# A change to a kernel

A Trainium2 kernel in raw Bass. Each change is traced through the code before it is run; then its result is given, and at the end why.

## The inputs

From the reference program:

~~~python
kernel_name = 'mk_xattn_ffn_d2_seqx_r4_b40b0f'
~~~

The reference program's inputs, by name, type and shape:

~~~text
x: float32 [2, 1024, 256]
ctx_1024: float32 [2, 77, 256]
mask_BxS2_bf1: bool [2, 77]
L0_xattn_Wq: float32 [256, 256]
L0_xattn_bq: float32 [256]
L0_xattn_Wk: float32 [256, 256]
L0_xattn_bk: float32 [256]
L0_xattn_Wv: float32 [256, 256]
L0_xattn_bv: float32 [256]
L0_xattn_Wo: float32 [256, 256]
L0_xattn_bo: float32 [256]
L0_xattn_rk_table: float32 [257, 16]
L0_xattn_rv_table: float32 [257, 16]
L0_ffn_router_weight: float32 [8, 256]
L0_ffn_router_bias: float32 [8]
L0_ffn_gate_up_proj: float32 [8, 256, 1024]
L0_ffn_gate_up_bias: float32 [8, 1024]
L0_ffn_down_proj: float32 [8, 512, 256]
L0_ffn_down_bias: float32 [8, 256]
L1_xattn_ln_x_g: float32 [256]
L1_xattn_ln_x_b: float32 [256]
L1_xattn_ln_l_g: float32 [256]
L1_xattn_ln_l_b: float32 [256]
L1_xattn_qn_g: float32 [64]
L1_xattn_kn_g: float32 [64]
L1_xattn_Wq: float32 [256, 1024]
L1_xattn_Wkv: float32 [256, 2048]
L1_xattn_Wout: float32 [1024, 256]
L1_xattn_bout: float32 [256]
L1_ffn_Wg: float32 [256, 8]
L1_ffn_W1: float32 [8, 256, 1024]
L1_ffn_b1: float32 [8, 1024]
L1_ffn_W2: float32 [8, 1024, 256]
L1_ffn_b2: float32 [8, 256]
~~~

## The kernel

This version passes the check below. Parts that the changes do not touch are left out, as marked.

~~~python
from contextlib import ExitStack, contextmanager
import concourse.bass as bass
from concourse import mybir
import numpy as np
F32 = mybir.dt.float32
F32R = mybir.dt.float32r
BF16 = mybir.dt.bfloat16
I32 = mybir.dt.int32
U32 = mybir.dt.uint32
U8 = mybir.dt.uint8
ALU = mybir.AluOpType
ACT = mybir.ActivationFunctionType
AX = mybir.AxisListType
P = 128
BATCH, SEQ, E = 2, 1024, 256
CTX = 77
TOKENS = BATCH * SEQ
TILES = TOKENS // P
EC = E // P
# ... lines 20 to 25 left out
LN_GROUP = 4
# ... lines 27 to 33 left out
BANK = 512
NE = 8
# ... lines 36 to 52 left out
        self.engine, self.sem, self.n = engine, sem, 0
# ... lines 54 to 59 left out
def residual_norm(nc, x, ident_in, xres, ident, xn, xnT, load_rest):
    name = "a0ln"
    with phase(nc) as ctx:
        sb = lambda n, s, d=F32: ctx.enter_context(nc.sbuf_tensor(f"{name}_{n}", s, d))
        sem = lambda n: nc.alloc_semaphore(f"{name}_{n}")
# ... lines 65 to 69 left out
        turned = [ctx.enter_context(nc.psum_tensor(f"{name}_turned{i}", [P, EC, P], F32)) for i in range(4)]
        x_loaded, ident_loaded = [sem(f"x_loaded{g}") for g in range(TILES // LN_GROUP)], sem("ident_loaded")
        stats_done, moments_done, variance_done = sem("stats_done"), sem("moments_done"), sem("variance_done")
        exponent_set, rstd_done, dst_done = sem("exponent_set"), sem("rstd_done"), sem("dst_done")
        turned_done, copied = sem("turned_done"), sem("copied")
        block = ctx.enter_context(nc.Block())
        @block.sync
        def _(sp):
            tiles = x.rearrange("b (t p) e -> p (b t) e", p=P)
            for g in range(TILES // LN_GROUP):
                cols = slice(g * LN_GROUP, (g + 1) * LN_GROUP)
                sp.dma_start(xres[:, cols, :], tiles[:, cols, :]).then_inc(x_loaded[g], 16)
            sp.dma_start(ident[:, :], ident_in).then_inc(ident_loaded, 16)
            load_rest(sp)
        @block.vector
        def _(dve):
            def moments_of(g):
                tiles = range(g * LN_GROUP, (g + 1) * LN_GROUP)
# ... lines 88 to 94 left out
                cols = slice(tiles.start, tiles.stop)
                nc.vector.tensor_scalar(variance[:, cols], moments[:, cols, 1], LN_EPS, None, ALU.add).then_inc(variance_done, 1)
            moments_of(0)
            for g in range(TILES // LN_GROUP):
                if (g + 1) * LN_GROUP < TILES:
                    moments_of(g + 1)
                dve.wait_ge(rstd_done, g + 1)
                for t in range(g * LN_GROUP, (g + 1) * LN_GROUP):
                    nc.vector.tensor_scalar(xn[:, t, :], xres[:, t, :], moments[:, t, 0:1], rstd[:, t:t + 1],
                                            ALU.subtract, ALU.mult).then_inc(dst_done, 1)
        @block.gpsimd
        def _(pool):
            nc.gpsimd.memset(exponent[:, :], -0.5).then_inc(exponent_set, 1)
            pool.wait_ge(exponent_set, 1)
            for g in range(TILES // LN_GROUP):
                pool.wait_ge(variance_done, g + 1)
                cols = slice(g * LN_GROUP, (g + 1) * LN_GROUP)
                nc.gpsimd.tensor_tensor(rstd[:, cols], variance[:, cols], exponent[:, cols], ALU.pow).then_inc(rstd_done, 1)
        @block.tensor
        def _(pe):
            pe.wait_ge(ident_loaded, 16)
            for t in range(TILES):
                pe.wait_ge(dst_done, t + 1)
                if t >= 4:
                    pe.wait_ge(copied, t - 3)
                for c in range(EC):
                    ins = nc.tensor.transpose(turned[t % 4][:, c, :], xn[:, t, c * P:(c + 1) * P], ident[:, :])
                ins.then_inc(turned_done, 1)
        @block.scalar
        def _(act):
            for t in range(TILES):
                act.wait_ge(turned_done, t + 1)
                nc.scalar.activation(xnT[:, :, t * P:(t + 1) * P], turned[t % 4][:, :, :], ACT.Copy).then_inc(copied, 1)
class Context:
    def __init__(self, nc, ctx):
        sb = lambda n, s, d=F32: ctx.enter_context(nc.sbuf_tensor(f"a1_{n}", s, d))
# ... lines 131 to 137 left out
class ContextPrelude:
    def __init__(self, nc, ctx, I, C, ident):
        self.nc, self.I, self.C, self.ident = nc, I, C, ident
        sb = lambda n, s, d=F32: ctx.enter_context(nc.sbuf_tensor(f"a1n_{n}", s, d))
        sem = lambda n: nc.alloc_semaphore(f"a1n_{n}")
# ... lines 143 to 148 left out
        self.pc = ctx.enter_context(nc.psum_tensor("a1_pc", [P, EC, BATCH, 128], F32))
# ... lines 150 to 152 left out
    def sync(self, sp):
# ... lines 154 to 158 left out
        sp.dma_start(self.mask[:, :, :].rearrange("p b k -> p (b k)"),
                     I["mask"].to_broadcast([P, BATCH * CTX])).then_inc(self.loaded, 16)
# ... lines 161 to 185 left out
    def tensor(self, pe):
        pe.wait_ge(self.cn_done, BATCH)
        for b in range(BATCH):
            for e in range(EC):
                ins = self.nc.tensor.transpose(self.pc[:, e, b, 0:CTX], self.cn[:, b, e * P:(e + 1) * P], self.ident[0:CTX, 0:CTX])
# ... lines 191 to 197 left out
def layer0_attention(nc, I, xres, ident, C, router, norms):
    with phase(nc) as ctx:
        sb = lambda n, s, d=F32: ctx.enter_context(nc.sbuf_tensor(f"a0_{n}", s, d))
        sem = lambda n: nc.alloc_semaphore(f"a0_{n}")
# ... lines 202 to 215 left out
        with ExitStack() as c2:
            sb2 = lambda n, s, d=F32: c2.enter_context(nc.sbuf_tensor(f"a0p_{n}", s, d))
            sem2 = lambda n: nc.alloc_semaphore(f"a0p_{n}")
            xn = sb2("xn", [P, TILES, E])
            xnT = sb2("xnT", [P, EC, TOKENS])
# ... lines 221 to 230 left out
            def load_rest(sp):
# ... lines 232 to 236 left out
                sp.dma_start(bv[:, :], I["L0_xattn_bv"].to_broadcast([CTX, E])).then_inc(loaded, 16)
                sp.dma_start(rv0[:, :], I["rv_far"].to_broadcast([CTX, E])).then_inc(loaded, 16)
                sp.dma_start(bo[:, :], I["L0_xattn_bo"].to_broadcast([P, E])).then_inc(loaded, 16)
                sp.dma_start(mask[:, :], I["head_mask"]).then_inc(loaded, 16)
                sp.dma_start(relk[:, :, :], I["rel_k"]).then_inc(loaded, 16)
            residual_norm(nc, I["x"], I["ident"], xres, ident, xn, xnT, load_rest)
            pq = [c2.enter_context(nc.psum_tensor(f"a0_pq{i}", [P, BANK], F32)) for i in range(4)]
            pk = c2.enter_context(nc.psum_tensor("a0_pk", [P, EC, BATCH * CTX], F32))
            pv = c2.enter_context(nc.psum_tensor("a0_pv", [CTX, BATCH, E], F32))
            context = ContextPrelude(nc, c2, I, C, ident)
# ... lines 247 to 267 left out
            def _(pe):
# ... lines 269 to 279 left out
                for g in range(EC):
                    for n in range(TOKENS // BANK):
                        i = g * (TOKENS // BANK) + n
                        if i >= 4:
                            pe.wait_ge(q_out, i - 3)
                        for c in range(EC):
                            ins = nc.tensor.matmul(pq[i % 4][:, :], W["Wq"][:, c, g * P:(g + 1) * P],
                                                   xnT[:, c, n * BANK:(n + 1) * BANK], start=c == 0, stop=c == EC - 1)
# ... lines 288 to 290 left out
            def _(act):
# ... lines 292 to 296 left out
                for g in range(EC):
                    for n in range(TOKENS // BANK):
                        i = g * (TOKENS // BANK) + n
                        act.wait_ge(q_done, i + 1)
                        nc.scalar.activation(QT[:, g, n * BANK:(n + 1) * BANK], pq[i % 4][:, :], ACT.Identity,
# ... lines 302 to 304 left out
            def _(dve):
# ... lines 306 to 310 left out
                for i in range(NEAR):
                    s.mark(nc.vector.tensor_tensor(
                        rblock[:, i, :, :], relk[:, i, :].unsqueeze(1).to_broadcast([P, GROUP, BAND]),
                        mask[:, :].unsqueeze(2).to_broadcast([P, GROUP, BAND]), ALU.mult))
# ... lines 315 to 327 left out
                for far in range(2):
                    for b in range(BATCH):
                        for g in range(HEAD_GROUPS):
                            nc.vector.tensor_tensor(
                                kblock[:, far, b, g, :, :],
                                kT[:, far, g, b * CTX:(b + 1) * CTX].unsqueeze(1).to_broadcast([P, GROUP, CTX]),
                                mask[:, :].unsqueeze(2).to_broadcast([P, GROUP, CTX]), ALU.mult)
# ... lines 335 to 363 left out
        ps = ctx.enter_context(nc.psum_tensor("a0_ps", [P, SB, BANK], F32))
        pt = [ctx.enter_context(nc.psum_tensor(f"a0_pt{i}", [P, TURN, P], F32)) for i in range(2)]
        po = ctx.enter_context(nc.psum_tensor("a0_po", [P, H0, V0], F32))
        py = ctx.enter_context(nc.psum_tensor("a0_py", [P, BANK], F32))
# ... lines 368 to 438 left out
        def _(pe):
# ... lines 440 to 444 left out
            def bands(k):
                n, half = divmod(k, 2)
                t = near_tiles[n]
                banks_read(scored)
                for j in range(SB):
                    if k:
                        pe.wait_ge(d_out, SB * (k - 1) + j + 1)
                    g, h = divmod((half * SB + j) * DHEADS, GROUP)
# ... lines 453 to 455 left out
            def scores(i):
# ... lines 457 to 459 left out
                for j in range(SB):
                    if banded:
                        pe.wait_ge(d_out, SB * (banded - 1) + j + 1)
                    g, h = divmod(j * GB, GROUP)
# ... lines 464 to 466 left out
            def turn(n):
                i, r, blocks = ROUNDS[n]
                t = value_order[i]
                if r == 0:
                    pe.wait_ge(p_done, soft_order.index(t) + 1)
                if n >= 2:
                    pe.wait_ge(t_out, n - 1)
                if is_band(blocks) and not is_band(ROUNDS[n - 1][2]):
                    pe.wait_ge(p_back[near_tiles.index(t)], 16)
                for j, block_ in enumerate(blocks):
                    if t not in near_tiles:
                        ins = nc.tensor.transpose(pt[n % 2][:, j, :], prob[:, prob_slot[t], block_ * P:(block_ + 1) * P], ident[:, :])
                        continue
                    h, c = block_
                    if c is None:
                        ins = nc.tensor.transpose(pt[n % 2][0:CTX, j, :], near_prob[:, near_tiles.index(t), :, h], ident[:, :])
                    else:
                        rows = slice(c * (BAND // 2), (c + 1) * (BAND // 2))
                        ins = nc.tensor.transpose(pt[n % 2][0:BAND // 2, j, :],
                                                  band_prob[:, near_tiles.index(t) % 2, rows, h], ident[:, :])
                ins.then_inc(t_done, 1)
            def weigh(n):
# ... lines 489 to 494 left out
                for j, block_ in enumerate(blocks):
# ... lines 496 to 503 left out
                    else:
                        g, m = divmod(h, GROUP)
# ... lines 506 to 510 left out
            def turn_outputs(i):
# ... lines 512 to 514 left out
                for c in range(EC):
                    ins = nc.tensor.transpose(py[:, c * P:(c + 1) * P],
                                              O[:, c * GROUP:(c + 1) * GROUP, :].rearrange("p h d -> p (h d)"), ident[:, :])
# ... lines 518 to 531 left out
            turn(0)
            pe.wait_ge(v_placed, 16 * len(PLACES[1::2]))
            pe.wait_ge(v_set, 16 * len(PLACES[::2]))
            for n, (i, r, blocks) in enumerate(ROUNDS):
                if n + 1 < len(ROUNDS):
                    turn(n + 1)
# ... lines 538 to 553 left out
        def _(act):
            def copy_bands(k):
                n, half = divmod(k, 2)
                if half == 0 and n >= 2:
                    act.wait_ge(d_stored[n % 2], 16 * (n // 2))
                for j in range(SB):
                    act.wait_ge(d_done, SB * k + j + 1)
                    h = (half * SB + j) * DHEADS
                    nc.scalar.activation(dist[:, n % 2, :, h:h + DHEADS].rearrange("p j h -> p h j"),
                                         ps[:, j, 0:DHEADS * BAND].rearrange("p (h j) -> p h j", h=DHEADS),
                                         ACT.Copy).then_inc(d_out, 1)
# ... lines 565 to 583 left out
            for n, (i, r, blocks) in enumerate(ROUNDS):
# ... lines 585 to 588 left out
                nc.scalar.activation(probT[0:rows, n % 2, 0:k, :], pt[n % 2][0:rows, 0:k, :], ACT.Copy).then_inc(t_out, 1)
                if r == 2:
                    if i:
# ... lines 592 to 594 left out
                        nc.scalar.activation(OT[:, :, :], py[:, 0:E].rearrange("p (c n) -> p c n", c=EC),
                                             ACT.Copy).then_inc(ot_out, 1)
# ... lines 597 to 603 left out
            nc.scalar.activation(OT[:, :, :], py[:, 0:E].rearrange("p (c n) -> p c n", c=EC), ACT.Copy).then_inc(ot_out, 1)
        @block.vector
        def _(dve):
            s = Steps(dve, step)
            nc.vector.memset(prob[:, :, H0 * CTX:], 0.0).then_inc(padded, 1)
            def shift(i):
# ... lines 610 to 625 left out
                nc.vector.tensor_tensor(
                    shifted[:, :, :].rearrange("p (b h) k -> p b h k", b=SB), src,
                    peak[:, i % 2, :].rearrange("p (b h) -> p b h", b=SB).unsqueeze(3).to_broadcast([P, SB, GB, CTX]),
                    ALU.subtract).then_inc(s_shift, 1)
            def normalise(i):
# ... lines 631 to 634 left out
                nc.vector.tensor_tensor(O[:, :, :], po[:, :, 0:D0],
                                        rsum[:, :].unsqueeze(2).to_broadcast([P, H0, D0]), ALU.mult).then_inc(o_out, 1)
# ... lines 637 to 655 left out
class RouterConstants:
    def __init__(self, nc, ctx, I):
        self.I = I
        sb = lambda n, s, d=F32: ctx.enter_context(nc.sbuf_tensor(f"router_{n}", s, d))
        self.Wr, self.br = [sb(f"Wr{i}", [P, EC, NE]) for i in range(2)], sb("br", [P, NE])
        self.iota, self.lane, self.before = sb("iota", [P, P]), sb("lane", [P, 2]), sb("before", [P, P])
        self.loaded = (nc.alloc_semaphore("router_loaded"), 96)
    def load(self, sp):
        I = self.I
        for dst, src in ((self.Wr[0][:, :, :], I["L0_router"].rearrange("(c p) n -> p c n", p=P)),
                         (self.Wr[1][:, :, :], I["L1_router"].rearrange("(c p) n -> p c n", p=P)),
                         (self.br[:, :], I["L0_ffn_router_bias"].to_broadcast([P, NE])),
                         (self.iota[:, :], I["iota"].to_broadcast([P, P])), (self.lane[:, :], I["lane"]), (self.before[:, :], I["before"])):
            sp.dma_start(dst, src).then_inc(self.loaded[0], 16)
class Norms:
    def __init__(self, nc, ctx, name, xres, order):
        self.nc, self.xres, self.order = nc, xres, order
        sb = lambda n, s, d=F32: ctx.enter_context(nc.sbuf_tensor(f"{name}_{n}", s, d))
        sem = lambda n: nc.alloc_semaphore(f"{name}_{n}")
# ... lines 675 to 678 left out
    def follow(self, dve, k, finished):
# ... lines 680 to 686 left out
        if k >= 6 and (k - 2) % LN_GROUP == 0:
            dve.wait_ge(self.moments_done, k - 2)
            cols = slice(k - 2 - LN_GROUP, k - 2)
            v.tensor_scalar(self.variance[:, cols], self.moments[:, cols, 1], LN_EPS, None, ALU.add).then_inc(self.variance_done, 1)
# ... lines 691 to 693 left out
    def gpsimd(self, pool):
# ... lines 695 to 697 left out
        for g in range(TILES // LN_GROUP):
            pool.wait_ge(self.variance_done, g + 1)
            cols = slice(g * LN_GROUP, (g + 1) * LN_GROUP)
            g_.tensor_tensor(self.rstd[:, cols], self.variance[:, cols], self.exponent[:, cols], ALU.pow).then_inc(self.rstd_done, 1)
    def normalise(self, dve, t, out):
        k = self.order.index(t)
        dve.wait_ge(self.rstd_done, k // LN_GROUP + 1)
# ... lines 705 to 708 left out
        sb = lambda n, s, d=F32: ctx.enter_context(nc.sbuf_tensor(f"{name}_{n}", s, d))
# ... lines 710 to 725 left out
        else:
            s.mark(v.tensor_tensor(self.rank[:, :, :], self.rank[:, :, :], self.M[:, :, :], ALU.mult))
            s.after(v.tensor_tensor(second, second, first, ALU.mult))
            s.mark(v.tensor_reduce(self.rk[:, :], self.rank[:, :, :], AX.X, ALU.add))
            s.after(v.scalar_tensor_tensor(total, first, 1e-9, second, ALU.add, ALU.add))
            s.mark(v.tensor_scalar(self.keep[:, :], self.rk[:, :], float(CAPACITY), None, ALU.is_lt))
            s.after(v.reciprocal(total, total))
            s.mark(v.tensor_tensor(gates[:, 0, :], first, total, ALU.mult))
            s.after(v.tensor_tensor(gates[:, 1, :], second, total, ALU.mult))
            g = gates[:, :, :].rearrange("p k t -> p (k t)")
            s.after(v.tensor_tensor(g, g, self.keep[:, :], ALU.mult))
def front(nc, name, layer, norms, xn, xnT, ident, lists, weights, router, xn_rows, rows_stored, load_weights):
    with phase(nc) as ctx:
        sb = lambda n, s, d=F32: ctx.enter_context(nc.sbuf_tensor(f"{name}_{n}", s, d))
        sem = lambda n: nc.alloc_semaphore(f"{name}_{n}")
# ... lines 741 to 748 stand in the diff
        rows_iota = sb("rows_iota", [P, P, HALF_SLOTS], BF16)
        logits = sb("logits", [P, TILES, NE])
        top = sb("top", [P, TILES, 8])
        topi = sb("topi", [P, TILES, 8], U32)
        pick = sb("pick", [P, TOPK, TILES])
        less = sb("less", [P, TILES, NE])
        gap = sb("gap", [P, TILES])
        M, rank = weights.M, weights.rank
        scan = [sb(f"scan{i}", [P, PAD + SLOT_COLS + 1, NE]) for i in range(2)]
        base = [sb(f"base{i}", [P, NE // 2 + NE + 1]) for i in range(2)]
        placed = sb("placed", [P, SLOT_COLS, NE])
        need = sb("need", [P, NE], I32)
        needb = sb("needb", [P, NE], I32)
        pos = sb("pos", [P, SLOT_COLS])
        posi = sb("posi", [P, SLOT_COLS], I32)
        part = sb("part", [P, 2, SLOT_COLS], I32)
        partf = sb("partf", [P, 2, SLOT_COLS], BF16)
        row1h = lists["row1h"]
        blk1h = sb("blk1h", [P, SLOT_COLS, 3, BLOCKS], BF16)
        wrap = sb("wrap", [P, BLOCKS])
# ... lines 769 to 778 stand in the diff
            sem(n) for n in ("logits_done", "logits_read", "iota_done", "masks_done", "counts_done", "hot_done", "inverse_done"))
        block = ctx.enter_context(nc.Block())
        @block.sync
        def _(sp):
            load_weights(sp, 0)
            for t in range(TILES):
                sp.wait_ge(dst_done, t + 1)
                sp.dma_start(xn_rows[t * P:(t + 1) * P, :], xn[:, t, :]).then_inc(rows_stored, 16)
            load_weights(sp, 1)
# ... lines 788 to 815 stand in the diff
                ins = nc.tensor.matmul(counts_at[:, k * NE:], ones[:, :], m[:, 0:(SLOT_COLS - k) * NE], start=k == 0, stop=k == WINDOW - 1)
            ins.then_inc(counts_done, 1)
            nc.tensor.matmul(pp[:, :], earlier[:, :], m, start=True, stop=True).then_inc(counts_done, 1)
            for s in range(SLOT_COLS):
                half, k = divmod(s, HALF_SLOTS)
                if k == 0:
                    pe.wait_ge(hot_done, half + 1)
                ins = nc.tensor.matmul(pinv[:, :, :], row1h[:, half, :, k], blk1h[:, s, :, :],
                                       start=s == 0, stop=s == SLOT_COLS - 1)
            ins.then_inc(inverse_done, 1)
        @block.scalar
        def _(act):
            def constant(k):
# ... lines 829 to 842 stand in the diff
            act.wait_ge(exps, 2)
        @block.vector
        def _(dve):
            s = Steps(dve, step)
            v = nc.vector
            def choose(g):
# ... lines 849 to 860 stand in the diff
                dve.wait_ge(step, s.n)
                for t in range(cols.start, cols.stop):
                    s.mark(v.max_index(topi[:, t, :], top[:, t, :], logits[:, t, :]))
                dve.wait_ge(step, s.n)
                s.after(v.tensor_copy(pick[:, :, cols], topi[:, cols, 0:TOPK].rearrange("p t k -> p k t")))
                v.tensor_tensor(M[:, :, :].rearrange("p (k t) e -> p k t e", k=TOPK)[:, :, cols, :],
                                iota[:, 0:NE].unsqueeze(1).unsqueeze(1).to_broadcast([P, TOPK, LN_GROUP, NE]),
                                pick[:, :, cols].unsqueeze(3).to_broadcast([P, TOPK, LN_GROUP, NE]), ALU.is_equal).then_inc(masks_done, 1)
            for g in range(TILES // LN_GROUP):
                for t in range(g * LN_GROUP, (g + 1) * LN_GROUP):
                    norms.normalise(dve, t, xn[:, t, :]).then_inc(dst_done, 1)
                if g == 1:
                    s.mark(v.memset(ones[:, :], 1.0))
# ... lines 874 to 881 stand in the diff
            v.tensor_tensor(gap[:, :], top[:, :, 1], top[:, :, 0], ALU.subtract).then_inc(shifted, 1)
            s.mark(v.tensor_scalar(weights.unused[:, :], iota[:, 0:BLOCKS], float(P), lane[:, 1:2], ALU.mult, ALU.add))
            end = PAD + SLOT_COLS + 1
            dve.wait_ge(counts_done, 1)
            counts = counts_at.rearrange("p (s e) -> p s e", e=NE)
            s.after(v.tensor_copy(scan[0][:, PAD + 1:, :], counts))
            src, k = 0, WINDOW
            while k < SLOT_COLS:
                a, b = scan[src], scan[1 - src]
                s.after(v.tensor_tensor(b[:, PAD + 1:, :], a[:, PAD + 1:, :], a[:, PAD + 1 - k:end - k, :], ALU.add))
                src, k = 1 - src, 2 * k
            counted = scan[src][:, PAD:, :]
            dve.wait_ge(counts_done, 2)
            s.mark(v.tensor_scalar(need[:, :], counted[:, SLOT_COLS, :], float(P - 1), None, ALU.add))
            v.tensor_tensor(rank[:, :, :], pp[:, :].rearrange("p (s e) -> p s e", e=NE), counted[:, 0:SLOT_COLS, :], ALU.add)
            dve.wait_ge(step, s.n)
# ... lines 898 to 906 left out
            s.after(v.scalar_tensor_tensor(placed[:, :, :], start.unsqueeze(1).to_broadcast([P, SLOT_COLS, NE]), float(P),
# ... lines 908 to 914 left out
            dve.wait_ge(iota_done, 5)
            for half in range(2):
                slots = slice(half * HALF_SLOTS, (half + 1) * HALF_SLOTS)
                blocks, shape = blk1h[:, slots], [P, HALF_SLOTS, BLOCKS]
                s.after(v.tensor_tensor(blocks[:, :, 2, :], iota[:, 0:BLOCKS].unsqueeze(1).to_broadcast(shape),
                                        partf[:, 1, slots].unsqueeze(2).to_broadcast(shape), ALU.is_equal))
                s.mark(v.tensor_scalar(blocks[:, :, 1, :], blocks[:, :, 2, :], lane[:, 0:1], None, ALU.mult))
                s.mark(v.tensor_tensor(blocks[:, :, 0, :], blocks[:, :, 2, :], iota[:, slots].unsqueeze(2).to_broadcast(shape), ALU.mult))
                v.tensor_tensor(row1h[:, half, :, :], rows_iota[:, :, :],
                                partf[:, 0, slots].unsqueeze(1).to_broadcast([P, P, HALF_SLOTS]), ALU.is_equal).then_inc(hot_done, 1)
            s.after(v.tensor_tensor(cmp[:, :, :], iota[:, 0:BLOCKS].unsqueeze(2).to_broadcast([P, BLOCKS, NE]),
                                    start.unsqueeze(1).to_broadcast([P, BLOCKS, NE]), ALU.is_ge))
# ... lines 927 to 934 left out
def experts(nc, name, layer, ident, lists, xn_rows, y_rows, up, down, bup, bdown, up_ready, down_ready, load_rest, ff, weights, follow):
# ... lines 936 to 940 left out
    with phase(nc) as ctx:
        sb = lambda n, s, d=F32: ctx.enter_context(nc.sbuf_tensor(f"{name}_{n}", s, d))
        sem = lambda n: nc.alloc_semaphore(f"{name}_{n}")
        ps = lambda n, s: ctx.enter_context(nc.psum_tensor(f"{name}_{n}", s, F32))
# ... lines 945 to 951 left out
        pxT = ps("pxT", [P, BANK])
        ph = ps("ph", [P, 2, UP])
        py = [ps(f"py{i}", [P, BANK]) for i in range(2)]
# ... lines 955 to 959 left out
        after = follow(ctx, h)
# ... lines 961 to 996 left out
        def _(pe):
            def turn_x(b, r):
                pe.wait_ge(gathered[r], (b - r) * (16 // GATHERS) + 16)
                reached(pe, xT_out, b)
                for c in range(EC):
                    ins = nc.tensor.transpose(pxT[:, c * P:(c + 1) * P], xg[:, r, c * P:(c + 1) * P], ident[:, :])
                ins.then_inc(xT_done, 1)
            def body(s, r):
# ... lines 1005 to 1009 left out
                if within(s):
# ... lines 1011 to 1013 left out
                    for k in range(UP // P):
                        cols = slice(k * P, (k + 1) * P)
                        for c in range(EC):
                            ins = nc.tensor.matmul(ph[:, q, cols], w[:, q, c, cols], xT[:, c, :], start=c == 0, stop=c == EC - 1)
# ... lines 1018 to 1032 left out
        def _(act):
            def copy_x(b):
                act.wait_ge(xT_done, b + 1)
                reached(act, h_done, b)
                nc.scalar.activation(xT[:, :, :], pxT[:, 0:E].rearrange("p (c n) -> p c n", c=EC), ACT.Copy).then_inc(xT_out, 1)
            def copy_w(b, q):
                e = act.value_load(lists["expert"][0:1, bass.ds(b, 1)], min_val=0, max_val=NE - 1)
                reached(act, h_done, b - 1)
                nc.scalar.activation(w[:, q, :, :].rearrange("p c n -> p (c n)"),
                                     up[:, bass.ds(e, 1), :, :].rearrange("p a c n -> p (a c n)"), ACT.Copy).then_inc(w_out, 1)
# ... lines 1043 to 1062 left out
        def _(dve):
# ... lines 1064 to 1066 left out
            def body(s, r):
# ... lines 1068 to 1070 left out
                if within(s):
# ... lines 1072 to 1074 left out
                    v.tensor_tensor(h[:, q, :].rearrange("p (k n) -> p k n", n=P), ph[:, q, :].rearrange("p (k n) -> p k n", n=P),
                                    bup[:, bass.ds(e, 1), :].rearrange("p a k -> p (a k)").unsqueeze(2).to_broadcast([P, UP // P, P]),
# ... lines 1077 to 1142 left out
class Bridge(Combine):
    def __init__(self, nc, ctx, gates, y_rows, xres, ident, C, latT, rows, banks):
# ... lines 1145 to 1147 left out
        self.ident, self.C, self.latT = ident, C, latT
        sb = lambda n, s, d=F32: ctx.enter_context(nc.sbuf_tensor(f"{name}_{n}", s, d))
        sem = lambda n: nc.alloc_semaphore(f"{name}_{n}")
# ... lines 1151 to 1154 left out
        self.turned = [banks[i // 2][:, i % 2 * BANK:i % 2 * BANK + E].rearrange("p (c n) -> p c n", c=EC) for i in range(4)]
        self.stats_done, self.moments_done, self.variance_done, self.exponent_set, self.rstd_done = (
            sem(n) for n in ("stats_done", "moments_done", "variance_done", "exponent_set", "rstd_done"))
        self.lat_done, self.turned_done, self.copied, self.stood_in = (
            sem(n) for n in ("lat_done", "turned_done", "copied", "stood_in"))
# ... lines 1160 to 1164 left out
    def copy(self, act, tiles):
        for t in tiles:
            act.wait_ge(self.turned_done, t + 1)
            for c in range(EC):
                ins = self.nc.scalar.activation(self.latT[:, c, t * P:(t + 1) * P], self.turned[t % 4][:, c, :], ACT.Identity,
                                                bias=self.C.lnb[:, c:c + 1], scale=self.C.lng[:, c:c + 1])
            ins.then_inc(self.copied, 1)
    def turn(self, pe, tiles):
        for t in tiles:
            pe.wait_ge(self.lat_done, t + 1)
            if t >= 4:
                pe.wait_ge(self.copied, t - 3)
            for c in range(EC):
                ins = self.nc.tensor.transpose(self.turned[t % 4][:, c, :], self.lat[t % 4][:, c * P:(c + 1) * P], self.ident[:, :])
            ins.then_inc(self.turned_done, 1)
    def power(self, pool, g):
        pool.wait_ge(self.variance_done, g + 1)
        cols = slice(g * LN_GROUP, (g + 1) * LN_GROUP)
        self.nc.gpsimd.tensor_tensor(self.rstd[:, cols], self.variance[:, cols], self.exponent[:, cols], ALU.pow).then_inc(self.rstd_done, 1)
    def fill(self, pool, b):
        g_ = self.nc.gpsimd
        pool.wait_ge(self.copied, b * (TILES // BATCH) + 1)
        x = self.C.ctxT[:, :, b * CTX:(b + 1) * CTX]
        first = self.latT[:, :, b * SEQ:b * SEQ + 1].to_broadcast([P, EC, CTX])
        g_.tensor_tensor(x, x, self.C.maskf[:, b, :].unsqueeze(1).to_broadcast([P, EC, CTX]), ALU.mult).then_inc(self.stood_in, 1)
        g_.tensor_tensor(self.stand_in[:, :, :], first, self.C.maskn[:, b, :].unsqueeze(1).to_broadcast([P, EC, CTX]),
# ... lines 1191 to 1193 left out
    def combine(self, dve, t):
# ... lines 1195 to 1200 left out
        if t % LN_GROUP == LN_GROUP - 1:
            dve.wait_ge(self.moments_done, t + 1)
            cols = slice(t + 1 - LN_GROUP, t + 1)
            v.tensor_scalar(self.variance[:, cols], self.moments[:, cols, 1], 1.0 + LN_EPS, LN_EPS * LN_EPS,
                            ALU.mult, ALU.add).then_inc(self.variance_done, 1)
    def normalise(self, dve, t):
        dve.wait_ge(self.rstd_done, t // LN_GROUP + 1)
        if t >= 4:
            dve.wait_ge(self.turned_done, t - 3)
        self.nc.vector.tensor_scalar(self.lat[t % 4], self.xres[:, t, :], self.moments[:, t, 0:1], self.rstd[:, t:t + 1],
                                     ALU.subtract, ALU.mult).then_inc(self.lat_done, 1)
def mixture(nc, I, norms, ident, layer, gates, y_rows, router, follow, xnT=None):
# ... lines 1213 to 1219 left out
    with phase(nc) as ctx:
        with ExitStack() as c2:
            sb = lambda n, s, d=F32: c2.enter_context(nc.sbuf_tensor(f"{name}_{n}", s, d))
            sem = lambda n: nc.alloc_semaphore(f"{name}_{n}")
# ... lines 1224 to 1232 left out
            xn = down[:, NE - lent:, :, :].rearrange("p e f n -> p (e f) n")
            if xnT is None:
                xnT = down[:, NE - 2 * lent:NE - lent, :, :].rearrange("p e f n -> p (e f n)").rearrange("p (c t) -> p c t", c=EC)
# ... lines 1236 to 1246 left out
            def load_rest(sp):
                sp.dma_start(bdown[:, :, :].rearrange("p e n -> p (e n)"),
                             I[wbdown].to_broadcast([P, NE * E])).then_inc(down_loaded, 16)
                load_down(sp, range(NE - lent, NE))
            front(nc, f"{name}r", layer, norms, xn, xnT, ident, lists, weights, router, xn_rows, rows_stored, load_weights)
            experts(nc, f"{name}e", layer, ident, lists, xn_rows, y_rows, up, down, bup, bdown,
                    (up_loaded, 16 * (NE + 1)), (down_loaded, 16 * (NE + 1)), load_rest, ff, weights,
                    lambda ctx, h: follow(ctx, f"{name}c", h))
class Pair:
    def __init__(self, g, b, hp, parity):
        self.g, self.b, self.hp, self.parity = g, b, hp, parity
    def previous(self):
        if isinstance(self.g, int):
            return Pair(self.g - 1, *divmod(self.g - 1, PAIRS), 1 - self.parity) if self.g else None
        return Pair(self.g - 1, self.b, self.hp - 1, 1 - self.parity)
    def next(self):
        if isinstance(self.g, int):
            return Pair(self.g + 1, *divmod(self.g + 1, PAIRS), 1 - self.parity) if self.g + 1 < BATCH * PAIRS else None
# ... lines 1265 to 1270 left out
PIECES = ["Ka", "Kb", "c", "Qa", "Qb", "V0", "Kta", "V1", "Ktb", "Qta", "Ktc", "V2", "Qtb", "V3"]
# ... lines 1272 to 1294 left out
def layer1_attention(nc, I, xres, ident, C, latT, W, w_loaded, gates, y_rows, norms):
    with phase(nc) as outer:
# ... lines 1297 to 1300 left out
        sb = lambda n, s, d=F32: attn.enter_context(nc.sbuf_tensor(f"a1_{n}", s, d))
        sem = lambda n: nc.alloc_semaphore(f"a1_{n}")
# ... lines 1303 to 1316 left out
        qgam = sb("qgam", [P, 2, BANK])
# ... lines 1318 to 1327 left out
        slot = [attn.enter_context(nc.psum_tensor(f"a1_slot{i}", [P, 3 * BANK], F32)) for i in range(2)]
        side = attn.enter_context(nc.psum_tensor("a1_side", [P, BANK], F32))
        po = attn.enter_context(nc.psum_tensor("a1_po", [P, BANK], F32))
        po_t = po[:, 0:2 * P]
        sums, py = slot[0][:, 3 * BANK - 2 * P:], slot[1][:, 3 * BANK - E:]
# ... lines 1333 to 1337 left out
        exped, turned, probT_act, probT_dve, row_summed, inverted, widened, r_turned, r_out = (
            sem(n) for n in ("exped", "turned", "probT_act", "probT_dve", "row_summed", "inverted", "widened", "r_turned", "r_out"))
        weighed, normalised, y_done, added, based = (sem(n) for n in ("weighed", "normalised", "y_done", "added", "based"))
        k_spread, q_spread = sem("k_spread"), [sem(f"q_spread{k}") for k in range(2)]
        bridge = Bridge(nc, attn, gates, y_rows, xres, ident, C, latT, probT, slot)
        NSET = 3
        def two_banks(x):
            return x[:, 0:2 * BANK].rearrange("p (n k) -> p n k", n=2)[:, :, 0:CUT]
# ... lines 1346 to 1349 left out
        def _(sp):
# ... lines 1351 to 1356 left out
            sp.dma_start(bout[:, :], I["L1_xattn_bout"].to_broadcast([P, E])).then_inc(w_out_loaded, 16)
            def spread_keys(pair, step):
                lo = {"Kta": 0, "Ktb": BANK, "Ktc": SEQ}[step]
                hi = min(lo + BANK, KEYS)
# ... lines 1361 to 1365 left out
            def spread_queries(pair, k):
                sp.wait_ge(qlow, pair.g * 2 + (k + 1))
                for h in range(2):
                    for part in range(2):
                        sp.dma_start(QHL[part * D1:(part + 1) * D1, pair.parity, h, k * BANK:(k + 1) * BANK].bitcast(F32),
                                     QT[h * D1:(h + 1) * D1, part, k * BANK:(k + 1) * BANK].bitcast(F32)).then_inc(q_spread[k], 16)
# ... lines 1372 to 1384 left out
        def _(pool):
# ... lines 1386 to 1396 left out
            def lengths(pair):
                n = pair.g
                for j, (nat, var, inv, step) in enumerate(((knat, kvar, kinv, "c"), (qnat, qvar, qinv, "Qb"))):
# ... lines 1400 to 1413 left out
                    g_.tensor_tensor(x, x, inv[:, :].unsqueeze(2).to_broadcast([P, 2 * tiles, D1]), ALU.mult).then_inc(scaled, 1)
            def split(pair, first):
                n = pair.g
                for k, step in enumerate(QUERY_TURNS):
                    cols = slice(k * BANK, (k + 1) * BANK)
# ... lines 1419 to 1421 left out
                    g_.tensor_tensor(QT[:, 0, cols], qgam[:, k, :], one[:, :].to_broadcast([P, BANK]), ALU.mult).then_inc(qhigh, 1)
                    pool.wait_ge(qhigh, n * 2 + (k + 1))
                    g_.tensor_tensor(QT[:, 1, cols], qgam[:, k, :], QT[:, 0, cols], ALU.subtract).then_inc(qlow, 1)
# ... lines 1425 to 1439 left out
            g_.tensor_tensor(xres[:, :, :], xres[:, :, :], bout[:, :].unsqueeze(1).to_broadcast([P, TILES, E]),
# ... lines 1441 to 1447 left out
        def _(pe):
# ... lines 1449 to 1453 left out
            def piece(pair, step):
                k = PIECES.index(step)
                if k or not (isinstance(pair.g, int) and pair.g == 0):
                    before = PIECES[k - 1]
                    owner = pair if k else Pair(pair.g - 1, 0, 0, 0)
                    if before in COPIED:
                        pe.wait_ge(act_freed, count(owner, before, COPIED))
                    else:
                        pe.wait_ge(dve_freed, count(owner, before, SPLIT))
# ... lines 1463 to 1477 left out
                else:
                    pe.wait_ge(scaled, pair.g * 2 + (1 if step[0] == "K" else 2))
                    nat = knat if step[0] == "K" else qnat
                    if step == "Ktc":
                        ins = t_.transpose(side[:, 0:CTX], nat[0:CTX, S, :], ident[0:CTX, 0:CTX])
                    else:
                        for j in range(HALF):
                            ins = t_.transpose(side[:, j * P:(j + 1) * P], nat[:, lo + j, :], ident[:, :])
                ins.then_inc(filled, 1)
            def score(pair, u):
# ... lines 1488 to 1494 left out
                for i, lo, hi in ((2, 2 * CUT, W2), (0, 0, CUT), (1, CUT, 2 * CUT)):
                    for part in range(2):
                        ins = t_.matmul(out[:, i * BANK:i * BANK + hi - lo], q, KHL[:, pair.parity, h, part, lo:hi],
                                        start=part == 0, stop=part == 1)
                    ins.then_inc(bank_filled, 1)
            def turn(pair, u):
                out = slot[u % 2]
                t_.transpose(out[0:CTX, SEQ:SEQ + P], prob[:, u % 2, SEQ:KEYS], ident[:, :]).then_inc(turned, 1)
                for j in range(S):
                    ins = t_.transpose(out[:, j * P:(j + 1) * P], prob[:, u % 2, j * P:(j + 1) * P], ident[:, :])
                    if j % HALF == HALF - 1:
                        ins.then_inc(turned, 1)
# ... lines 1507 to 1521 left out
            def turn_sums(pair, gi):
                pe.wait_ge(widened, pair.g * GROUPS + (gi + 1))
                for t in range(2):
                    ins = t_.transpose(sums[:, t * P:(t + 1) * P],
                                       rwide[:, t, :, :].rearrange("p h d -> p (h d)"), ident[:, :])
# ... lines 1527 to 1533 left out
            for step in PIECES:
                if step in TILES_BEFORE:
                    bridge.turn(pe, TILES_BEFORE[step])
                    if step[0] == "K" and len(step) == 2:
                        pe.wait_ge(bridge.copied, TILES_BEFORE[step].stop)
                piece(start, step)
            bridge.turn(pe, LAST_TILES)
            pe.wait_ge(bridge.copied, TILES)
# ... lines 1542 to 1545 left out
            def body(pair):
                after = pair.next()
                for u in range(0, UNITS, 2):
# ... lines 1549 to 1552 left out
                    turn(pair, u)
# ... lines 1554 to 1556 left out
                    turn(pair, u + 1)
# ... lines 1558 to 1580 left out
        def _(act):
            a_ = nc.scalar
            def piece(pair, step):
# ... lines 1584 to 1592 left out
                if step in QUERY_TURNS:
# ... lines 1594 to 1596 left out
                    a_.activation(qgam[:, k, :], side[:, :], ACT.Copy, scale=gamma[:, 0:1]).then_inc(act_freed, 1)
                elif step in ("Ka", "Kb", "Qa", "Qb"):
                    a_.activation((K if step[0] == "K" else Q)[:, lo:lo + HALF], half, ACT.Copy).then_inc(act_freed, 1)
                elif step == "c":
                    a_.activation(K[0:CTX, S], half[0:CTX, 0], ACT.Copy)
                    a_.activation(Vp[0:CTX, S], half[0:CTX, 1], ACT.Identity,
                                  scale=valid[:, pair.b:pair.b + 1]).then_inc(act_freed, 1)
                elif step[0] == "V":
                    lo = 2 * int(step[1])
                    a_.activation(Vp[:, lo:lo + 2], half[:, 0:2], ACT.Copy).then_inc(act_freed, 1)
                else:
                    if step == "Kta" and not first:
                        act.wait_ge(k_spread, pair.g * 192)
                    lo = {"Kta": 0, "Ktb": BANK, "Ktc": SEQ}[step]
                    hi = min(lo + BANK, KEYS)
                    a_.activation(KT[:, 0, lo:hi], side[:, 0:hi - lo], ACT.Copy).then_inc(high, 1)
            def exponentials(pair, u):
# ... lines 1614 to 1617 left out
                a_.activation(prob[:, u % 2, 2 * CUT:], slot[u % 2][:, 2 * BANK:2 * BANK + REST], ACT.Exp, bias=bias).then_inc(exped, 1)
            def copy_rest(pair, u):
# ... lines 1620 to 1624 left out
                act.wait_ge(turned, (pair.g * UNITS + u) * 3 + 3)
                t, h = tile_head(u)
                a_.activation(probT[:, u // 4 % 2, HALF:KT_TILES, h, u % 2 * P:(u % 2 + 1) * P],
                              slot[u % 2][:, HALF * P:KT_TILES * P].rearrange("p (t q) -> p t q", q=P), ACT.Copy).then_inc(probT_act, 1)
            start = Pair(0, 0, 0, 0)
            for step in PIECES:
                if step in TILES_BEFORE:
                    bridge.copy(act, TILES_BEFORE[step])
                piece(start, step)
            bridge.copy(act, LAST_TILES)
# ... lines 1635 to 1652 left out
        def _(dve):
# ... lines 1654 to 1658 left out
            for i in range(2):
                v.memset(slot[i][:, 2 * BANK:], 0.0).then_inc(padded, 1)
            def peak(pair, u):
# ... lines 1662 to 1664 left out
                v.tensor_reduce(part[:, 2:3], slot[u % 2][:, 2 * BANK:2 * BANK + REST], AX.X, ALU.max).then_inc(part_peaked, 1)
# ... lines 1666 to 1669 left out
            def piece(pair, step):
                if step in SPLIT:
                    dve.wait_ge(high, count(pair, step, SPLIT))
                    lo = {"Kta": 0, "Ktb": BANK, "Ktc": SEQ}[step]
                    hi = min(lo + BANK, KEYS)
# ... lines 1675 to 1680 left out
            def copy_first(pair, u):
                dve.wait_ge(turned, (pair.g * UNITS + u) * 3 + 2)
# ... lines 1683 to 1693 left out
            def invert(pair, gi):
# ... lines 1695 to 1698 left out
                v.tensor_copy(rwide[:, :, :, :], r.unsqueeze(3).to_broadcast([P, 2, 2, D1])).then_inc(widened, 1)
# ... lines 1700 to 1706 left out
            def finished(k):
                b, t = divmod(k, S)
# ... lines 1709 to 1725 left out
            def scale(pair, j):
# ... lines 1727 to 1729 left out
                v.tensor_tensor(x, x, inv[:, :].unsqueeze(2).to_broadcast([P, 2 * nat.shape[1], D1]), ALU.mult).then_inc(scaled, 1)
# ... lines 1731 to 1757 left out
            def body(pair):
                after = pair.next()
                for u in range(0, UNITS, 2):
# ... lines 1761 to 1767 left out
                    if u % 4 == 2 and one_before[0]:
                        dve.wait_ge(turned, (pair.g * UNITS + u) * 3 + 1)
                        copy_sums(*one_before)
                    copy_first(pair, u)
                    if two_before[0]:
                        if isinstance(pair.g, int) and pair.g == 0 and u == 8:
                            dve.wait_ge(based, 1)
                        dve.wait_ge(turned, (pair.g * UNITS + u + 1) * 3 + 1)
# ... lines 1776 to 1798 left out
def lay_out(inputs):
    a = {n: np.asarray(v) for n, v in inputs.items()}
    out = {"x": a["x"], "ident": np.eye(P, dtype=np.float32)}
# ... lines 1802 to 1815 left out
    out["before"] = np.triu(np.ones((P, P), np.float32), 1)
# ... lines 1817 to 1838 left out
def program(nc, I, out):
    with ExitStack() as ctx:
        xres = ctx.enter_context(nc.sbuf_tensor("xres", [P, TILES, E], F32))
        ident = ctx.enter_context(nc.sbuf_tensor("ident", [P, P], F32))
# ... lines 1843 to 1846 left out
        with ExitStack() as first:
            C = Context(nc, first)
            first_norms = Norms(nc, first, "m0n", xres, None)
            layer0_attention(nc, I, xres, ident, C, router, first_norms)
            with phase(nc) as inner:
# ... lines 1852 to 1854 left out
                mixture(nc, I, first_norms, ident, 0, gates, y_rows[0], router, lambda ctx, name, h: Prefetch(W, w_loaded, I), latT)
                layer1_attention(nc, I, xres, ident, C, latT, W, w_loaded, gates, y_rows[0], last_norms)
        mixture(nc, I, last_norms, ident, 1, gates, y_rows[1], router,
# ... lines 1858 to 1869 left out
~~~

## The check

Each version is built for the chip and then run in the instruction-level simulator with its race detector on. The run must end, and the outputs must be finite and agree with the reference within bounds. A version can fail by a data race, a semaphore race, a deadlock, NaN or inf, wrong values, a read of memory that it has not written, or a refusal by the build. The simulator fills memory that was never written with NaN and refuses most reads of bytes that still belong to an earlier tile.

## Change 1, to the kernel above

~~~diff
--- before.py
+++ after.py
@@ -741,8 +741,10 @@
         Wr, br, iota, lane, before, constants_loaded = router.Wr[layer], router.br, router.iota, router.lane, router.before, router.loaded
         HALF_SLOTS = SLOT_COLS // 2
         PAD = SLOT_COLS // 2
-        turned = [ctx.enter_context(nc.psum_tensor(f"{name}_turned{i}", [P, EC, P], F32)) for i in range(4)]
-        dst_done = sem("dst_done")
+        turned = [ctx.enter_context(nc.psum_tensor(f"{name}_turned{i}", [P, 2, EC, P], F32)) for i in range(3)]
+        across = [ctx.enter_context(nc.psum_tensor(f"{name}_across{i}", [NE, BANK], F32)) for i in range(2)]
+        logitsT = sb("logitsT", [NE, 2, BANK])
+        dst_done, across_done, across_copied = sem("dst_done"), sem("across_done"), sem("across_copied")
         turned_done, copied = sem("turned_done"), sem("copied")
         ones = sb("ones", [P, P], BF16)
         earlier = sb("earlier", [P, P], BF16)
@@ -769,10 +771,10 @@
         cmp = sb("cmp", [P, BLOCKS, NE])
         own = sb("own", [P, BLOCKS])
         low = sb("low", [P, BLOCKS])
-        pl = [ctx.enter_context(nc.psum_tensor(f"{name}_pl{i}", [P, LN_GROUP, BANK // LN_GROUP], F32)) for i in range(2)]
+        pl = ctx.enter_context(nc.psum_tensor(f"{name}_pl", [P, TILES, NE], F32))
         pp = ctx.enter_context(nc.psum_tensor(f"{name}_pp", [P, SLOT_COLS * NE], F32))
         WINDOW = 4
-        counts_at = turned[0][:, :, :].rearrange("p c n -> p (c n)")
+        counts_at = turned[0][:, 0].rearrange("p c n -> p (c n)")
         pinv = ctx.enter_context(nc.psum_tensor(f"{name}_pinv", [P, 3, BLOCKS], F32))
         step, shifted, exps = sem("step"), sem("shifted"), sem("exps")
         logits_done, logits_read, iota_done, masks_done, counts_done, hot_done, inverse_done = (
@@ -788,28 +790,45 @@
             sp.wait_ge(rows_stored, 16 * TILES)
         @block.tensor
         def _(pe):
-            def logits_of(t):
-                g, k = divmod(t, LN_GROUP)
-                pe.wait_ge(copied, t + 1)
-                if k == 0 and g >= 2:
-                    pe.wait_ge(logits_read, g - 1)
+            def turn(h):
+                pe.wait_ge(dst_done, 2 * h + 2)
+                if h >= 3:
+                    pe.wait_ge(copied, h - 2)
+                for k in range(2):
+                    for c in range(EC):
+                        ins = nc.tensor.transpose(turned[h % 3][:, k, c, :], xn[:, 2 * h + k, c * P:(c + 1) * P], ident[:, :])
+                ins.then_inc(turned_done, 1)
+            def logits_across(g):
+                pe.wait_ge(copied, 2 * g + 2)
+                if g == 0:
+                    pe.wait_ge(*constants_loaded)
+                if g >= 2:
+                    pe.wait_ge(across_copied, g - 1)
                 for c in range(EC):
-                    ins = nc.tensor.matmul(pl[g % 2][:, k, 0:NE], xnT[:, c, t * P:(t + 1) * P], Wr[:, c, :],
+                    ins = nc.tensor.matmul(across[g % 2][:, :], Wr[:, c, :], xnT[:, c, g * BANK:(g + 1) * BANK],
                                            start=c == 0, stop=c == EC - 1)
+                ins.then_inc(across_done, 1)
+            def logits_back(g):
+                pe.wait_ge(across_copied, g + 1)
+                if g:
+                    pe.wait_ge(logits_read, g)
+                for k in range(LN_GROUP):
+                    ins = nc.tensor.transpose(pl[:, g * LN_GROUP + k, :], logitsT[:, g % 2, k * P:(k + 1) * P], ident[0:NE, 0:NE])
                 ins.then_inc(logits_done, 1)
-            for t in range(TILES):
-                pe.wait_ge(dst_done, t + 1)
-                if t >= 4:
-                    pe.wait_ge(copied, t - 3)
-                for c in range(EC):
-                    ins = nc.tensor.transpose(turned[t % 4][:, c, :], xn[:, t, c * P:(c + 1) * P], ident[:, :])
-                ins.then_inc(turned_done, 1)
-                if t == 2:
-                    pe.wait_ge(*constants_loaded)
-                if t >= 2:
-                    logits_of(t - 2)
-            logits_of(TILES - 2)
-            logits_of(TILES - 1)
+            for h in range(4):
+                turn(h)
+            logits_across(0)
+            turn(4)
+            turn(5)
+            logits_across(1)
+            logits_back(0)
+            turn(6)
+            turn(7)
+            logits_across(2)
+            logits_back(1)
+            logits_across(3)
+            logits_back(2)
+            logits_back(3)
             pe.wait_ge(masks_done, TILES // LN_GROUP)
             m = M[:, :, :].rearrange("p s e -> p (s e)")
             for k in range(WINDOW):
@@ -829,14 +848,31 @@
                 rows = slice(k * P // 4, (k + 1) * P // 4)
                 nc.scalar.activation(rows_iota[:, rows, :], iota[:, rows].unsqueeze(2).to_broadcast([P, P // 4, HALF_SLOTS]),
                                      ACT.Copy).then_inc(iota_done, 1)
-            for t in range(TILES):
-                act.wait_ge(turned_done, t + 1)
-                nc.scalar.activation(xnT[:, :, t * P:(t + 1) * P], turned[t % 4][:, :, :], ACT.Copy).then_inc(copied, 1)
-                if t == 4:
-                    act.wait_ge(*constants_loaded)
-                    nc.scalar.activation(earlier[:, :], before[:, :], ACT.Copy).then_inc(iota_done, 1)
-                if 5 <= t < 9:
-                    constant(t - 5)
+            def copy(h):
+                act.wait_ge(turned_done, h + 1)
+                nc.scalar.activation(xnT[:, :, 2 * h * P:(2 * h + 2) * P].rearrange("p c (k n) -> p k c n", k=2), turned[h % 3][:, :, :, :],
+                                     ACT.Copy).then_inc(copied, 1)
+            def copy_logits(g):
+                act.wait_ge(across_done, g + 1)
+                if g >= 2:
+                    act.wait_ge(logits_done, g - 1)
+                nc.scalar.activation(logitsT[:, g % 2, :], across[g % 2][:, :], ACT.Copy).then_inc(across_copied, 1)
+            for h in range(4):
+                copy(h)
+            act.wait_ge(*constants_loaded)
+            nc.scalar.activation(earlier[:, :], before[:, :], ACT.Copy).then_inc(iota_done, 1)
+            copy_logits(0)
+            copy(4)
+            constant(0)
+            copy(5)
+            copy_logits(1)
+            constant(1)
+            copy(6)
+            copy(7)
+            copy_logits(2)
+            constant(2)
+            copy_logits(3)
+            constant(3)
             act.wait_ge(shifted, 2)
             nc.scalar.activation(weights.ex[:, :, :], less[:, :, :], ACT.Exp).then_inc(exps, 1)
             nc.scalar.activation(weights.second[:, :], gap[:, :], ACT.Exp).then_inc(exps, 1)
@@ -849,12 +885,12 @@
                 cols = slice(g * LN_GROUP, (g + 1) * LN_GROUP)
                 if g == 0:
                     dve.wait_ge(*constants_loaded)
-                dve.wait_ge(logits_done, cols.stop)
+                dve.wait_ge(logits_done, g + 1)
                 if layer == 0:
-                    v.tensor_tensor(logits[:, cols, :], pl[g % 2][:, :, 0:NE], br[:, :].unsqueeze(1).to_broadcast([P, LN_GROUP, NE]),
+                    v.tensor_tensor(logits[:, cols, :], pl[:, cols, :], br[:, :].unsqueeze(1).to_broadcast([P, LN_GROUP, NE]),
                                     ALU.add).then_inc(logits_read, 1)
                 else:
-                    v.tensor_copy(logits[:, cols, :], pl[g % 2][:, :, 0:NE]).then_inc(logits_read, 1)
+                    v.tensor_copy(logits[:, cols, :], pl[:, cols, :]).then_inc(logits_read, 1)
                 dve.wait_ge(logits_read, g + 1)
                 for t in range(cols.start, cols.stop):
                     s.mark(v.max(top[:, t, :], logits[:, t, :]))
@@ -874,8 +910,9 @@
                     for i in range(2):
                         s.mark(v.memset(scan[i][:, 0:PAD + 1, :], 0.0))
                         s.mark(v.memset(base[i][:, 0:NE // 2 + 1], 0.0))
-                if g:
-                    choose(g - 1)
+                if g >= 2:
+                    choose(g - 2)
+            choose(TILES // LN_GROUP - 2)
             choose(TILES // LN_GROUP - 1)
             v.tensor_tensor(less[:, :, :], logits[:, :, :], top[:, :, 0:1].to_broadcast([P, TILES, NE]),
                             ALU.subtract).then_inc(shifted, 1)
~~~

### Trace

1. The diff, hunk by hunk.
 - PSUM and semaphores: `turned` becomes three `[P, 2, EC, P]` tensors. `across` (two of `[NE, BANK]`), SBUF `logitsT` `[NE, 2, BANK]`, `across_done` and `across_copied` are new.
 - `pl` becomes one `[P, TILES, NE]`, and `counts_at` becomes `turned[0][:, 0]`.
 - PE: transposes go in pairs of tiles, logits are formed transposed (8 x 512) and then turned back. `logits_done` now counts groups.
 - ACT: `copy(h)` moves two tiles, `copy_logits(g)` is new, and `constant(k)` and the `earlier` copy move.
 - DVE: `choose` waits `logits_done >= g + 1` and reads `pl[:, cols, :]`.
 - DVE: `choose` lags by two groups.

2. PSUM space. Each `turned` is 2·2·128·4 = 2048 B, one bank, so 3 banks. `across` is 512·4 = 2048 B, 2 banks. `pl` is 16·8·4 = 512 B, `pp` is SLOT_COLS·NE·4 (with two picks per token, 32·8·4 = 1024 B), and `pinv` is a bank at most, as before. At a bank each this is 3+2+1+1+1 = 8, the limit; the old layout was 4+2+1+1 = 8. Packed tightly it is smaller. It fits either way.

3. SBUF. `logitsT` adds 2·512·4 = 4096 B per partition. The total cannot be formed because `up`, `down` and other sizes stand in omitted lines, so only a residual doubt remains.

4. Does `turned` get overwritten before it is read? `turn(h)` for h >= 3 waits `copied >= h - 2`. `copy(j)` brings `copied` to j+1, so h=3 waits 1 (copy 0, slot 0), h=5 waits 3 (copy 2, slot 2), h=7 waits 5 (copy 4, slot 1). Each is the last reader of its slot. The copy waits `turned_done >= h + 1`, incremented on the last of four transposes, and the Trainium skill's TensorE page says matmuls complete in program order. Closed.

5. Source tiles. `turn(h)` reads `xn` tiles 2h and 2h+1 after `dst_done >= 2h + 2`: h=0 waits 2, h=7 waits 16. Exact.

6. Layout of the copy. The output `xnT[:, :, 2hP:(2h+2)P]` viewed as `p k c n` has steps 128, row of c, 1. The input is written as `turned[h % 3][:, k, c, :]`, order k, c, n. Both are [P, 2, 2, 128], partition plus three dims, 512 elements in one bank. The element of tile 2h+k, chunk c, lands at `xnT[:, c, (2h+k)P + n]`. Correct.

7. `logits_across(g)` reads `xnT` columns 512g to 512g+511, tiles 4g..4g+3, copies 2g and 2g+1, so `copied >= 2g + 2` is right: 2, 4, 6, 8. The product is `Wr[:, c, :]`.T @ `xnT[:, c, ...]`, K=128, M=8, N=512, output [8, 512], one bank. The start flag is on c=0 and the two matmuls are adjacent, so no other group opens between. Both operands are the pair the old matmul used, with roles swapped. `Wr` is guarded by `constants_loaded` at g=0.

8. Reuse of `across`. g=2 waits `across_copied >= 1` (group 0), g=3 waits 2 (group 1). `copy_logits(g)` waits `across_done >= g + 1`. PE writes one bank while ACT may read the other. No collision.

9. Reuse of `logitsT`. `copy_logits(2)` waits `logits_done >= 1`, the end of `logits_back(0)`, last reader of half 0; `copy_logits(3)` waits 2. Its reader waits `across_copied >= g + 1`. All 512 columns on 8 partitions are written before they are read, so no NaN arises.

10. The turn back. `logitsT[:, g % 2, k*P:(k+1)*P]` is [8, 128], the identity is `ident[0:NE, 0:NE]`, the output `pl[:, 4g+k, :]` is [128, 8]. Shapes agree and fp32 goes to fp32. Token n of tile 4g+k lands on partition n, as `choose` wants.

11. Do PE and DVE meet in the single bank of `pl`? The PSUM page says two engines on one bank and quadrant at once collide even at disjoint columns. `logits_back(g)` for g >= 1 waits `logits_read >= g`, so `choose(g-1)` has read. `choose(g)` waits `logits_done >= g + 1`, and the next write waits for `logits_read >= g + 1`. Strict alternation; `logits_back(0)` precedes every read. If `pl` shared a bank with `pp` or `pinv`, those are written only after `masks_done >= 4`, past every `pl` read.

12. Could the longer waits form a cycle? DVE normalises 0-3, 4-7, 8-11 without needing PE, then enters `choose(0)`, needing `logits_done` 1.
 - PE reaches it through turns 0-5 (`dst_done` at most 12), `logits_across(1)` (`copied` 4) and `logits_back(0)` (`across_copied` 1).
 - ACT gives `copied` 4, then `copy_logits(0)` after `across_done` 1, which PE issues before turn 4. `turn(4)` and `turn(5)` want `copied` 2 and 3.
 - DVE then normalises 12-15, and turns 6 and 7 get `dst_done` 14 and 16. ACT copies 5, runs `copy_logits(1)` on `across_done` 2 (already issued), then copies 6 and 7.
 - `choose(1)` needs `logits_back(1)`, which needs `logits_read` 1 and `across_copied` 2. `logits_across(2)` before it needs `copied` 6. All available.
 - `copy_logits(3)` needs `logits_done` 2, issued before `logits_across(3)`. `logits_back(2)` needs `logits_read` 2, and `logits_back(3)` needs 3 from `choose(2)`. No cycle.

13. `counts_at`: 256 floats in `turned[0]`, [P, 256]. Its last reader is `copy(6)`, and PE waited `copied >= 8` in `logits_across(3)` before the counts. `turned[0][:, 0]` leaves p, c, n, matching the rearrange string.

14. Moved constants. `earlier` is written after `copy(3)` and before `copy(4)`, and PE's `copied >= 8` comes after it, as the old `copied` 16 did. `iota_done` still totals 1 + 4 = 5, which the DVE wait expects. `ones`, `scan` and `base` memsets come at g=1, before `choose(0)`, whose `step` wait precedes its `masks_done`. Covered.

15. Each semaphore has one incrementing engine, and none of the visible waits keeps an old unit: `copied`, `turned_done` and `logits_done` users are all rewritten.

16. In layer 1 `xnT` may lie inside `down`. Whether a weight load follows its last read depends on `load_weights`, which is left out. The printed lines show no such failure, but the last read of `xnT` is now placed a little differently in time.

17. Values: the same sums over 256 features, then an exact turn by identity; a near tie in the router could only move by rounding.

18. Forecast: the riskiest new access is `logits_back(g)` writing the bank of `pl` that DVE reads, closed by `pe.wait_ge(logits_read, g)`. The remaining doubts are 4 KiB of SBUF and the unseen load order. The version should pass.

Verdict before the run: it passes the check (chance of passing: 86 in 100).

### Result

The version passed the check. It also gave the right result on a Trainium2 chip.

## Why change 1 passed

A near version deadlocked:

~~~text
DeadlockException: Deadlock detected!
simulate(): machine quiescent with 24 timeline(s) still parked — deadlock:
  core 0 I-2475: parked on SemWait { wait: SyncWait { sync_type: semaphore, id: 117, ant_name: Some("m0r_dst_done"), wait_mode: sem_ge_imm, wait_value: Some(9), wait_reg: None }, receive_overhead_ns: 0 }
  core 0 I-2526: parked on SemWait { wait: SyncWait { sync_type: semaphore, id: 117, ant_name: Some("m0r_dst_done"), wait_mode: sem_ge_imm, wait_value: Some(10), wait_reg: None }, receive_overhead_ns: 12 }
[cut]
~~~

From that version to this one:

~~~diff
--- before.py
+++ after.py
@@ -911,6 +911,7 @@
                         s.mark(v.memset(scan[i][:, 0:PAD + 1, :], 0.0))
                         s.mark(v.memset(base[i][:, 0:NE // 2 + 1], 0.0))
-                if g:
-                    choose(g - 1)
+                if g >= 2:
+                    choose(g - 2)
+            choose(TILES // LN_GROUP - 2)
             choose(TILES // LN_GROUP - 1)
             v.tensor_tensor(less[:, :, :], logits[:, :, :], top[:, :, 0:1].to_broadcast([P, TILES, NE]),
~~~

The tightest place is the order between DVE and PE. PE issues `turn(4)` and `turn(5)` before `logits_back(0)`, the only source of the first `logits_done`. Their `pe.wait_ge(dst_done, 2 * h + 2)` asks for 10 and 12. DVE must therefore finish tiles 0 to 11 before `choose(0)` waits `logits_done >= 1`. `if g >= 2: choose(g - 2)` does this: at g = 2 the tiles are normalised first, so `dst_done` is 12. At g = 3 it reaches 16 before `choose(1)`, which covers `turn(6)` and `turn(7)` (14 and 16).

The near version called `choose(g - 1)` from g = 1, with `dst_done` at 8. DVE waited for `logits_done`, while PE stood at `turn(4)`. The message shows waits on `m0r_dst_done` for 10 and 9. The 10 matches `turn(4)`, likely on PE. The 9 matches the row store of tile 8, `sp.wait_ge(dst_done, t + 1)`. The message names no engine.

The code decides the case: engine programs wait in order, so every wait must be met by increments issued before the other engine blocks on something that comes only after that wait. Besides this, `pe.wait_ge(logits_read, g)` keeps PE and DVE apart in the one tensor `pl`, as the PSUM page requires.

The trace in hindsight. Step 12 decided it: it has DVE normalise tiles 0 to 11 before `choose(0)` and walks PE through turns 0 to 5 with `dst_done` at most 12, which is exactly the edge the near version broke. Steps 4 to 11 and 13 recount correctly, including the reuse of `turned`, `across` and `logitsT`. Step 3 left the SBUF total open and step 16 left the layer 1 weight loads open, both because of left-out lines; step 2 took SLOT_COLS as 32 from an assumed two picks. The pass settles that the 4096 added bytes fit and that the checked run meets no race there; the chip run gave the right result.

To carry over. When a pipeline on one engine is reordered so that its first result comes after more input stages, check that the engine which waits for that result has already issued every input those stages wait for.
